# A change to a kernel

A Trainium2 kernel in raw Bass. Each change is traced through the code before it is run; then its result is given, and at the end why.

## The inputs

From the reference program:

~~~python
kernel_name = 'mk_hybrid_d1_jaxref_r8_c8f875'
~~~

The reference program's inputs, by name, type and shape:

~~~text
L0_attn_a_query: float32 [4, 256, 256]
L0_attn_a_w_q: float32 [256, 2048]
L0_attn_a_b_q: float32 [2048]
L0_attn_a_w_k: float32 [256, 2048]
L0_attn_a_b_k: float32 [2048]
L0_attn_a_w_v: float32 [256, 2048]
L0_attn_a_b_v: float32 [2048]
L0_attn_a_w_o: float32 [2048, 256]
L0_attn_a_b_o: float32 [256]
L0_attn_b_Wq: float32 [2048, 256]
L0_attn_b_Wk: float32 [2048, 256]
L0_attn_b_Wv: float32 [2048, 256]
L0_attn_b_Wg: float32 [2048, 256]
L0_attn_b_Wo: float32 [256, 2048]
L0_attn_b_Ws1: float32 [16, 256]
L0_attn_b_Ws2: float32 [1024, 16]
L0_attn_b_bs2: float32 [1024]
L0_attn_b_g_norm_weight: float32 [128]
L0_ffn_weight: int8 [256, 256]
L0_ffn_w_scale: float32 [256, 1]
L0_ffn_bias: float32 [256]
~~~

## The kernel

This version passes the check below. Parts that the changes do not touch are left out, as marked.

~~~python
from contextlib import ExitStack
import concourse.bass as bass
from concourse import mybir
F32 = mybir.dt.float32
F32R = mybir.dt.float32r
BF16 = mybir.dt.bfloat16
F16 = mybir.dt.float16
I8 = mybir.dt.int8
ALU = mybir.AluOpType
ACT = mybir.ActivationFunctionType
AX = mybir.AxisListType
P = 128
B, T, D = 4, 256, 256
HEADS = 16
PAIRS = HEADS // 2
TILES = B * T // P
C = D // P
HALF = B * T // 2
HT = TILES // 2
# ... lines 20 to 26 stand in the diff
RMS_EPS = 1e-5
QUANT_EPS = 1e-7
CLAMP = 32.0
ROUND = 12582912.0
K_ID, K_ZERO, K_NEG, K_TRI, K_COS, K_SIN, K_QCOS, K_QSIN, K_END = 0, 128, 256, 384, 768, 1024, 1280, 1536, 1792
A_TASKS = ["q0", "q1", "k0", "k1", "v0", "v1", "v2", "v3"]
B_TASKS = ["s", "q0", "q1", "z", "k0", "k1", "c0", "c1", "c2", "et", "c3"]
B_FILLS = [[0, 1, 2, 3, 4, 5], [6, 7, None, 8, 9, 10]]
NA, NB = len(A_TASKS), len(B_TASKS)
def layer_kernel(nc, x_in, a_wq, a_bq, a_wk, a_bk, a_wv, a_bv, a_wo, a_bo,
                 b_wq, b_wk, b_wv, b_wg, b_wo, b_ws1, b_ws2, b_bs2, b_gw,
                 f_w, f_ws, f_bias, consts, out):
    with ExitStack() as ctx:
        def sb(name, shape, dt=F32):
            return ctx.enter_context(nc.sbuf_tensor(name, shape, dt))
        def sem(name):
            return ctx.enter_context(nc.semaphore(name))
        ps = ctx.enter_context(nc.psum_tensor("ps", [P, 8, 512], F32))
        PJ = [ps[:, 0, :], ps[:, 1, :]]
        W_ = [ps[:, 2, :], ps[:, 3, :]]
        X_ = [ps[:, 4, :], ps[:, 5, :]]
        O_ = ps[:, 6, :]
        Y_ = ps[:, 7, :]
        const = sb("const", [P, K_END])
        ident = const[:, K_ID:K_ID + P]
        tri3 = const[:, K_TRI:K_TRI + 384]
# ... lines 53 to 65 stand in the diff
        wo = sb("wo", [P, 2, D])
        wos = sb("wos", [P, 2, D])
        qT = sb("qT", [P, 2, B * T])
        kT = sb("kT", [P, 2, B * T])
# ... lines 70 to 79 left out
        accT = sb("accT", [P, C, B * T])
        bv_b = sb("bv_b", [P, HD])
        bo_b = sb("bo_b", [P, D])
        bq = sb("bq", [P, HEADS])
        bqs = sb("bqs", [P, HEADS])
        bk = sb("bk", [P, HEADS])
        negmax = sb("negmax", [P, 2, 2])
# ... lines 87 to 94 stand in the diff
        es_lo = sb("es_lo", [P, HALF], F32R)
        sums = sb("sums", [P, 2 * P], F32R)
# ... lines 97 to 102 stand in the diff
        ok = sb("ok", [P, 2, 2, M])
        okmax = sb("okmax", [P, 4])
        oke = sb("oke", [P, 2, 2, M])
        oksum = sb("oksum", [P, 4])
        okinv = sb("okinv", [P, 4])
        qp = sb("qp", [P, 2, 2 * M])
        z0 = sb("z0", [P, 2, T])
        og = sb("og", [P, 4 * P])
        osq = wv[:, :, :].rearrange("p c n -> p (c n)")
# ... lines 112 to 127 left out
        qbT = sb("qbT", [P, C, B * T], BF16)
        w8 = sb("w8", [P, C, D // 4], mybir.dt.int32)
        w8b = sb("w8b", [P, C, D], BF16)
# ... lines 131 to 134 left out
        x_ld = [sem("x_ld%d" % b) for b in range(B)]
        const_ld = sem("const_ld")
        table_ld = sem("table_ld")
        bias_ld = sem("bias_ld")
        small_ld = sem("small_ld")
        cast_done = sem("cast_done")
# ... lines 141 to 147 stand in the diff
                self.stats, self.mv, self.eps, self.rstd, self.xn = (
                    sem(n + x) for x in ("stats", "mv", "eps", "rstd", "xn"))
        class Transposed:
            def __init__(self, n):
                self.tr_ps, self.hi, self.lo = (sem(n + x) for x in ("tr_ps", "hi", "lo"))
        class Ffn:
            def __init__(self, n, banks):
                self.amax, self.sc, self.rs, self.qm, self.qb, self.tr, self.qT, self.ps, self.y, self.y16, self.acc = (
                    sem(n + x) for x in ("amax", "sc", "rs", "qm", "qb", "tr", "qT", "ps", "y", "y16", "acc"))
                self.banks = banks
        norms = [Norm("ln%d_" % k) for k in range(4)]
        xts = [Transposed("xt%d_" % m) for m in range(2)]
# ... lines 160 to 167 stand in the diff
                self.score_ps, self.o_ps, self.y_ps, self.y_acc = (sem(n + x) for x in ("score_ps", "o_ps", "y_ps", "y_acc"))
                self.oT = sem(n + "oT")
                self.o_hi, self.o_lo, self.wo_hi, self.wo_lo = (sem(n + x) for x in ("o_hi", "o_lo", "wo_hi", "wo_lo"))
        a, b_ = Phase("a_"), Phase("b_")
        a_masked, a_max, a_exp, a_rinv, a_norm, a_pt_ps, a_pt = (sem("a_" + n) for n in ("masked", "max", "exp", "rinv", "norm", "pt_ps", "pt"))
        (b_es, b_es_hi, b_es_lo, b_sums, b_rotmul, b_rotcos, b_recip_done, b_rope, b_sc, b_okps, b_okn, b_okmax, b_oksub, b_okexp, b_oksum, b_okinv, b_qp1,
         b_qp, b_qt_ps, b_z, b_w2_ps, b_w2, b_oss, b_oms, b_orms, b_og0, b_og, b_ogt_ps, b_gt,
         b_wos) = (sem("b_" + n) for n in (
# ... lines 176 to 189 left out
        def _(sp):
            xv = x_in.rearrange("(n p) d -> p n d", p=P)
            sp.dma_start(acc[:, 0:2, :], xv[:, 0:2, :]).then_inc(x_ld[0], 16)
            sp.dma_start(const[:, 0:K_TRI], consts[:, 0:K_TRI]).then_inc(const_ld, 16)
            def load_qk(ph, wq_d, wk_d, cols):
                sp.dma_start(w_raw[:, 0, :, :], wq_d.rearrange("(c p) n -> p c n", p=P)[:, :, cols]).then_inc(ph.wqk_ld, 16)
                sp.dma_start(w_raw[:, 1, :, :], wk_d.rearrange("(c p) n -> p c n", p=P)[:, :, cols]).then_inc(ph.wqk_ld, 16)
            def load_v(cols):
                sp.dma_start(wv[:, :, :], a_wv.rearrange("(c p) n -> p c n", p=P)[:, :, cols]).then_inc(a.wv_ld, 16)
            def load_vg(cols):
                for o, w_d in ((0, b_wv), (2 * P, b_wg)):
                    sp.dma_start(wc[:, :, o:o + 2 * P], w_d.rearrange("(c p) n -> p c n", p=P)[:, :, cols]
                                 ).then_inc(b_.wv_ld, 16)
            def load_o(ph, wo_d, rows):
                sp.dma_start(wo[:, :, :], wo_d[rows, :].rearrange("(h p) n -> p h n", p=P)).then_inc(ph.wo_ld, 16)
            pair0 = slice(0, 2 * P)
            sp.dma_start(acc[:, 2:4, :], xv[:, 2:4, :]).then_inc(x_ld[1], 16)
            load_qk(a, a_wq, a_wk, pair0)
            for b in (2, 3):
                sp.dma_start(acc[:, 2 * b:2 * b + 2, :], xv[:, 2 * b:2 * b + 2, :]).then_inc(x_ld[b], 16)
            sp.dma_start(bq[:, :], a_bq).then_inc(bias_ld, 16)
            sp.dma_start(bk[:, :], a_bk).then_inc(bias_ld, 16)
            sp.dma_start(bv_b[:, :], a_bv.rearrange("(o n) -> o n", o=1).to_broadcast([P, HD])).then_inc(bias_ld, 16)
            sp.dma_start(bo_b[:, :], a_bo.rearrange("(o n) -> o n", o=1).to_broadcast([P, D])).then_inc(bias_ld, 16)
            load_v(pair0)
            load_o(a, a_wo, pair0)
            sp.dma_start(w8[:, :, :], f_w.rearrange("(c p) n -> p c n", p=P)).then_inc(small_ld, 16)
            sp.dma_start(ws_b[:, :], f_ws.rearrange("n o -> o n").to_broadcast([P, D])).then_inc(small_ld, 16)
# ... lines 218 to 232 stand in the diff
            sp.wait_ge(a.w_lo, a.splits * PAIRS)
            load_qk(b_, b_wq, b_wk, pair0)
            load_vg(pair0)
            sp.wait_ge(a.y_ps, B * PAIRS + 1)
            load_o(b_, b_wo, pair0)
            with sp.Fori(1, PAIRS) as i:
                cols = bass.ds(i * (2 * P), 2 * P)
                sp.wait_ge(b_.w_lo, b_.splits * i)
                load_qk(b_, b_wq, b_wk, cols)
                load_vg(cols)
                sp.wait_ge(b_.wo_hi, i)
                load_o(b_, b_wo, cols)
            ov = out.rearrange("(n p) d -> p n d", p=P)
            for b in range(B):
                sp.wait_ge(ffns[1].acc, b + 1)
                sp.dma_start(ov[:, 2 * b:2 * b + 2, :], acc[:, 2 * b:2 * b + 2, :]).then_inc(out_st, 16)
            sp.wait_ge(out_st, 16 * B)
        @block.gpsimd
# ... lines 251 to 260 stand in the diff
                g.tensor_scalar(var8[:, two], mv[:, two, 1], LN_EPS, None, ALU.add).then_inc(n.eps, 1)
                pool.wait_ge(n.eps, b + 1)
# ... lines 263 to 269 stand in the diff
                g.tensor_tensor(wo_lo[:, :, :], raw[:, :, :], wo_hi[:, :, :].bitcast(F32), ALU.subtract).then_inc(ph.wo_lo, 1)
            def ffn_add(f, b):
                two = slice(2 * b, 2 * b + 2)
                pool.wait_ge(ffns[f].y16, b + 1)
                g.tensor_tensor(acc[:, two, :], acc[:, two, :], y16[:, 2 * (b % 2):2 * (b % 2) + 2, :], ALU.add).then_inc(ffns[f].acc, 1)
            pool.wait_ge(init_done, 1)
            for b in range(B):
                ln_rsqrt(0, b)
# ... lines 278 to 283 stand in the diff
                return g.memset(accT[:, :, :], 0.0)
            g.memset(oT_hi[:, 1, :, :].bitcast(F32), 0.0)
            g.memset(oT_lo[:, 1, :, :].bitcast(F32), 0.0)
            zero_outputs()
            pool.wait_ge(norms[0].xn, TILES)
# ... lines 289 to 298 stand in the diff
            split_tail(b_, 0, 1)
            ln_rsqrt(1, 2)
            ffn_add(0, 0)
            ln_rsqrt(2, 0)
# ... lines 303 to 305 left out
            split_tail(b_, 0, 2)
            pool.wait_ge(a.y_acc, y_count(B - 1))
            zero_outputs().then_inc(b_.y_acc, 1)
            def rope_mul(n, m, k):
# ... lines 310 to 312 left out
                g.tensor_tensor(ap, ap, const[:, col:col + T].unsqueeze(1).to_broadcast([P, 2, T]), ALU.mult
                                ).then_inc(b_rotmul, 1)
            def exp_tail(phase, half):
                pool.wait_ge(b_es_hi, phase + 1)
                g.tensor_tensor(es_lo[:, :].rearrange("p (t m) -> p t m", t=HT), es[:, HT * half:HT * half + HT, :],
                                es_hi[:, :].bitcast(F32).rearrange("p (t m) -> p t m", t=HT), ALU.subtract).then_inc(b_es_lo, 1)
            def rms(x):
                pool.wait_ge(b_oss, x + 1)
                g.tensor_tensor(oms[:, :], oss[:, :], eps4[:, :], ALU.add).then_inc(b_oms, 1)
# ... lines 322 to 327 left out
            def b_body(i, last):
                x = i * B
                for b in range(B):
# ... lines 331 to 351 left out
                    if b == 2 and not last:
                        split_tail(b_, i + 1, 2)
# ... lines 354 to 357 left out
                    if b == 1 and not last:
                        split_tail(b_, i + 1, 1)
# ... lines 360 to 375 left out
            ffn_add(1, 2)
        @block.scalar
        def _(act):
            s = nc.scalar
# ... lines 380 to 392 stand in the diff
                s.activation(qbT[:, :, b * T:(b + 1) * T],
                             ps[:, ffns[f].banks[b], 0:D].bitcast(BF16).rearrange("p (c t) -> p c t", c=C), ACT.Copy
# ... lines 395 to 401 stand in the diff
            transposed(0, 1, 3)
            act.wait_ge(bias_ld, 16 * 4)
            s.activation(bqs[:, :], bq[:, :], ACT.Copy, scale=SCALE).then_inc(cast_done, 1)
            act.wait_ge(cast_done, 2)
            def a_qk(n, name, pair, half):
                bank, count, done = n
                m, h = "qk".index(name[0]), int(name[1])
                act.wait_ge(a.proj_ps, done)
                dst = (qT, kT)[m][:, h, half * HALF:(half + 1) * HALF]
                bias = (bqs, bk)[m][:, bass.ds(pair * 2 + h, 1)]
                s.activation(dst, PJ[bank], ACT.Identity, bias=bias, scale=(SCALE, 1.0)[m]).then_inc(a.proj_evac[bank], 1)
            def a_exp_step(x):
                for h in range(2):
                    act.wait_ge(a_max, 2 * x + h + 1)
                    for r, (lo, hi) in enumerate(((0, P), (P, 3 * P))):
                        last = s.activation(wt[:, h, lo:hi], wt[:, h, lo:hi], ACT.Exp, bias=negmax[:, h, r:r + 1],
                                            scale=(1.0, -1.0)[r], accum_out=rowsum[:, h, r:r + 1])
                    last.then_inc(a_exp, 1)
            def a_body(i, last):
                x = i * B
                for b in range(B):
                    rest = not (last and b >= 2)
                    half, pair = 1 - b // 2, i + b // 2
                    def fill(f):
                        k = 4 * b + f
                        if rest and b % 2 == 0:
                            bank, before = task(NA, i, k)
                            a_qk((bank, before, 2 * NA * i + NA + k + 1), A_TASKS[f], pair, half)
                    for h in range(2):
# ... lines 431 to 436 stand in the diff
                    if not (last and b == B - 1):
                        a_exp_step(x + b + 1)
                    act.wait_ge(a.o_ps, x + b + 1)
                    src = O_.rearrange("p (h t) -> p h t", h=2)
                    if last:
                        s.activation(oT, src, ACT.Copy).then_inc(a.oT, 1)
                    else:
                        s.activation(oT_hi[:, b // 2, :, (b % 2) * T:(b % 2 + 1) * T], src, ACT.Copy).then_inc(a.o_hi, 1)
                    if last and b == 2:
                        act.wait_ge(a.proj_ps, 2 * NA * PAIRS)
                        split_head(b_, 0, 0)
                        split_head(b_, 0, 1)
                    if last and b == 3:
                        split_head(b_, 0, 2)
# ... lines 451 to 454 left out
                    if b == 0 and not last:
                        for m in range(2):
                            act.wait_ge(a.proj_ps, 2 * NA * i + NA + 2 * m + 2)
                            split_head(a, i + 1, m)
            for f in range(4):
                a_qk((f % 2, f // 2, f + 1), A_TASKS[f], 0, 0)
# ... lines 461 to 468 stand in the diff
                a_body(i, False)
            a_body(PAIRS - 1, True)
            act.wait_ge(table_ld, 16)
# ... lines 472 to 477 stand in the diff
            def b_task(n, name, j, half, phase, recips=None):
                bank, count, done = n
                tl = slice(HT * half, HT * (half + 1))
                if name == "s":
                    act.wait_ge(b_.proj_evac[bank], count + 1)
                    s.activation(es[:, tl, :], clip.rearrange("p (t m) -> p t m", t=HT), ACT.Exp).then_inc(b_es, 1)
                    act.wait_ge(b_es, phase + 1)
                    s.activation(es_hi[:, :].rearrange("p (t m) -> p t m", t=HT), es[:, tl, :], ACT.Copy).then_inc(b_es_hi, 1)
                elif name[0] in "qk":
                    k = int(name[1])
                    act.wait_ge(b_.proj_ps, done)
                    if j >= 0:
                        act.wait_ge(b_rope, j)
                    s.activation(rot[:, k, :], PJ[bank], ACT.Copy)
                    s.activation(rot_s[0:M, k, :], PJ[bank][M:P, :], ACT.Copy)
                    s.activation(rot_s[M:P, k, :], PJ[bank][0:M, :], ACT.Copy).then_inc(b_.proj_evac[bank], 1)
                elif name == "z":
                    act.wait_ge(b_.proj_ps, done)
                    if recips is not None:
                        act.wait_ge(b_recip_done, recips)
                    s.activation(zs[:, :], PJ[bank], ACT.Copy).then_inc(b_.proj_evac[bank], 1)
                elif name == "et":
                    act.wait_ge(b_.proj_ps, done)
                    s.activation(esT[:, half * HALF:(half + 1) * HALF], PJ[bank], ACT.Copy).then_inc(b_.proj_evac[bank], 1)
                elif name[0] == "c":
                    k = int(name[1])
                    act.wait_ge(b_.proj_ps, done)
                    s.activation(v[:, HT * half + k, :], PJ[bank][:, 0:2 * P], ACT.Copy)
                    s.activation(gt[:, k % 2, :], PJ[bank][:, 2 * P:4 * P], ACT.Tanh, scale=0.5).then_inc(b_gt, 1)
# ... lines 507 to 509 left out
            def b_body(i, last):
                x = i * B
                for b in range(B):
# ... lines 513 to 531 left out
                    if b == 0:
                        act.wait_ge(b_.wo_ld, i * 16 + 16)
                        s.activation(wos[:, :, :], wo[:, :, :], ACT.Copy, scale=gwh[:, 0:1]).then_inc(b_wos, 1)
                    if b == 2 and not last:
                        act.wait_ge(b_.proj_ps, 2 * NB * i + 2 * NB)
# ... lines 537 to 540 left out
                    if b == 1 and not last:
                        s.activation(wo_hi[:, :, :], wo[:, :, :], ACT.Copy, scale=gwh[:, 0:1]).then_inc(b_.wo_hi, 1)
                    t(1 if first else 7)
                    if b == 1 and not last:
                        act.wait_ge(b_.proj_ps, 2 * NB * i + NB + 6)
                        split_head(b_, i + 1, 0)
# ... lines 547 to 549 left out
                    for k in range(4):
                        cols = slice(k * P, (k + 1) * P)
                        ins = s.activation(osq[:, cols], O_[:, cols], ACT.Square, scale=float(P) ** -0.5,
                                           accum_out=oss[:, k:k + 1])
                    ins.then_inc(b_oss, 1)
                    if b == 1 and not last:
                        split_head(b_, i + 1, 1)
# ... lines 557 to 562 left out
                    src = X_[1].rearrange("p (h t) -> p h t", h=2)
                    if last:
                        s.activation(oT, src, ACT.Copy).then_inc(b_.oT, 1)
                    else:
                        s.activation(oT_hi[:, b // 2, :, (b % 2) * T:(b % 2 + 1) * T], src, ACT.Copy).then_inc(b_.o_hi, 1)
                    if not (last and b == B - 1):
                        b_okexp_step(x + b + 1)
                    if not first:
                        t(9)
                    if first:
# ... lines 573 to 579 stand in the diff
                b_task((j % 2, j // 2, j + 1), name, rr, 0, 0)
                if name == "s":
                    ffn_copy(0, 3)
                if name == "c0":
                    transposed(1, 2, ffns[0].banks[2])
                if name == "c1":
                    transposed(1, 3, ffns[0].banks[3])
# ... lines 587 to 597 left out
        def _(dve):
# ... lines 599 to 607 left out
            def ln_scale(k, b):
                dve.wait_ge(norms[k].rstd, b + 1)
                for t in (2 * b, 2 * b + 1):
                    d.tensor_scalar(xn[:, t, :], acc[:, t, :], mv[:, t, 0:1], rstd[:, t:t + 1],
                                    ALU.subtract, ALU.mult).then_inc(norms[k].xn, 1)
            def tail(m, b, bank):
                cols = slice(b * T, (b + 1) * T)
                dve.wait_ge(xts[m].hi, b + 1)
                d.tensor_tensor(xT_lo[:, :, cols], ps[:, bank, :].rearrange("p (c t) -> p c t", c=C),
                                xT_hi[:, :, cols].bitcast(F32), ALU.subtract).then_inc(xts[m].lo, 1)
            def ffn_quant(f, b):
# ... lines 619 to 628 left out
                for t in (2 * b, 2 * b + 1):
                    d.tensor_scalar(qm[:, t % 2, :], xn[:, t, :], qrs[:, t:t + 1], ROUND, ALU.mult, ALU.add).then_inc(F.qm, 1)
# ... lines 631 to 633 left out
                d.tensor_scalar(qb[:, 2 * (b % 2):2 * (b % 2) + 2, :], qm[:, :, :], ROUND, None, ALU.subtract).then_inc(F.qb, 1)
            def ffn_out(f, b):
                F = ffns[f]
                dve.wait_ge(F.ps, b + 1)
                if b >= 1:
                    dve.wait_ge(F.y16, b)
                for t in (2 * b, 2 * b + 1):
                    ins = d.scalar_tensor_tensor(out=y32[:, t % 2, :], in0=ps[:, F.banks[b], (t % 2) * D:(t % 2 + 1) * D],
# ... lines 642 to 646 left out
                d.tensor_tensor(y16[:, 2 * (b % 2):2 * (b % 2) + 2, :], y32[:, :, :], fb_b[:, :].unsqueeze(1).to_broadcast([P, 2, D]),
                                ALU.add).then_inc(F.y16, 1)
# ... lines 649 to 652 left out
            for b in range(2, B):
                ln_stats(0, b, x_ld[b], 16)
            for b in range(B):
                tail(0, b, 2 + b)
# ... lines 657 to 664 stand in the diff
                d.tensor_tensor(v[:, HT * half + f, :], PJ[bank][:, 0:2 * P], bv_b[:, bass.ds(pair * (2 * P), 2 * P)],
                                ALU.add).then_inc(a.proj_evac[bank], 1)
            def a_max_step(x):
                for h in range(2):
                    dve.wait_ge(a.score_ps, 2 * x + h + 1)
                    d.tensor_tensor(wt[:, h, 0:P], W_[h][:, 0:P], const[:, K_NEG:K_NEG + P], ALU.add).then_inc(a_masked, 1)
                    d.tensor_tensor_reduce(wt[:, h, P:3 * P], W_[h][:, P:3 * P], const[:, K_ZERO:K_ZERO + 2 * P], -1.0, 3e38,
                                           ALU.add, ALU.min, negmax[:, h, 1:2])
                    dve.wait_ge(a_masked, 2 * x + h + 1)
                    d.tensor_reduce(negmax[:, h, 0:1], wt[:, h, 0:P], AX.X, ALU.max, negate=True).then_inc(a_max, 1)
            def a_norm_step(x):
# ... lines 676 to 678 left out
                for h in range(2):
                    dve.wait_ge(a_rinv, 2 * x + h + 1)
                    for r, (lo, hi) in enumerate(((0, P), (P, 3 * P))):
                        ins = d.tensor_scalar(wt[:, h, lo:hi], wt[:, h, lo:hi], rinv[:, h, r:r + 1], None, ALU.mult)
                    ins.then_inc(a_norm, 1)
            def out_tail(ph, x, b, bank):
                half, cols = b // 2, slice((b % 2) * T, (b % 2 + 1) * T)
                dve.wait_ge(ph.o_hi, x + 1)
                d.tensor_tensor(oT_lo[:, half, :, cols], bank.rearrange("p (h t) -> p h t", h=2),
                                oT_hi[:, half, :, cols].bitcast(F32), ALU.subtract).then_inc(ph.o_lo, 1)
            def add_group(ph, x, b):
                c, half = group(b)
                cols = slice(half * HALF, (half + 1) * HALF)
                dve.wait_ge(ph.y_ps, x + 1)
                d.tensor_tensor(accT[:, c, cols], Y_, accT[:, c, cols], ALU.add).then_inc(ph.y_acc, 1)
            def add_y(ph, x, b):
                dve.wait_ge(ph.y_ps, x + 2)
                d.tensor_tensor(acc[:, 2 * b:2 * b + 2, :], Y_.rearrange("p (t n) -> p t n", t=2),
                                acc[:, 2 * b:2 * b + 2, :], ALU.add).then_inc(ph.y_acc, 1)
            def a_body(i, last):
                x = i * B
                for b in range(B):
                    rest = not (last and b >= 2)
                    half, pair = 1 - b // 2, i + b // 2
# ... lines 703 to 736 left out
                    if last and b == 3:
                        ln_stats(2, 0, ffns[0].acc, 1)
                        ffn_out(0, 1)
            a_max_step(0)
            dve.wait_ge(bias_ld, 16 * 4)
            for f in range(4):
                n = 4 + f
                a_v((n % 2, n // 2, n + 1), f, 0, 0)
                if f == 0:
                    a_norm_step(0)
            with dve.Fori(0, PAIRS - 1) as i:
                a_body(i, False)
            a_body(PAIRS - 1, True)
            ln_stats(1, 3, a.y_acc, y_count(3))
            ln_stats(2, 1, ffns[0].acc, 2)
            ln_scale(2, 0)
            ln_scale(2, 1)
            ln_scale(1, 2)
# ... lines 755 to 760 stand in the diff
                dve.wait_ge(b_.proj_evac[n[0]], n[1] + 1)
                col = (K_QCOS, K_COS)[m]
                ap = rot[:, k, :].rearrange("p (b t) -> p b t", b=2)
                d.tensor_tensor(ap, ap, const[:, col:col + T].unsqueeze(1).to_broadcast([P, 2, T]), ALU.mult
                                ).then_inc(b_rotcos, 1)
            def b_rope_add(r1, k, m, half):
                dve.wait_ge(b_rotcos, r1)
                dve.wait_ge(b_rotmul, r1)
                d.tensor_tensor((qT, kT)[m][:, k, half * HALF:(half + 1) * HALF], rot[:, k, :], rot_s[:, k, :],
                                ALU.add).then_inc(b_rope, 1)
            def b_clip_s(n, phase):
                bank, before, done = n
                dve.wait_ge(b_.proj_ps, done)
                d.tensor_scalar(clip, PJ[bank], -CLAMP, CLAMP, ALU.max, ALU.min).then_inc(b_.proj_evac[bank], 1)
            def b_recip(n, half, k):
                if n is not None:
                    dve.wait_ge(b_.proj_evac[n[0]], n[1] + 1)
                d.reciprocal(enz[:, HT * half + k, :], zs[:, k * P:(k + 1) * P]).then_inc(b_recip_done, 1)
            def b_gate(n, phase, k, half):
                dve.wait_ge(b_gt, HT * phase + k + 1)
                d.scalar_tensor_tensor(out=G[:, HT * half + k, :], in0=gt[:, k % 2, :], scalar=1.0,
                                       in1=PJ[n[0]][:, 2 * P:4 * P], op0=ALU.add, op1=ALU.mult
                                       ).then_inc(b_.proj_evac[n[0]], 1)
            def b_mask(dst, src, ready, count, done):
                dve.wait_ge(ready, count)
                d.tensor_tensor(dst, src[:, 0:384], tri3, ALU.mult).then_inc(done, 1)
# ... lines 787 to 789 left out
            def b_okn_max(x, b, phase):
                dve.wait_ge(b_recip_done, HT * phase + 2 * (b % 2) + 2)
# ... lines 792 to 800 left out
                d.tensor_tensor(oke[:, :, :, :].rearrange("p t h m -> p (t h) m"), ok[:, :, :, :].rearrange("p t h m -> p (t h) m"),
                                okmax[:, :].unsqueeze(2).to_broadcast([P, 4, M]), ALU.add).then_inc(b_oksub, 1)
            def b_slots(x):
# ... lines 804 to 811 left out
                d.tensor_tensor(ap, ap, okinv[:, :].unsqueeze(2).to_broadcast([P, 4, M]), ALU.mult).then_inc(b_qp, 1)
            def b_body(i, last):
                x = i * B
                for b in range(B):
# ... lines 816 to 862 left out
                    d.tensor_tensor(og[:, :].rearrange("p (a n) -> p a n", a=4), og[:, :].rearrange("p (a n) -> p a n", a=4),
                                    orms[:, :].unsqueeze(2).to_broadcast([P, 4, P]), ALU.mult).then_inc(b_og, 1)
# ... lines 865 to 898 left out
            ln_stats(2, 2, ffns[0].acc, 3)
            b_rope_add(2, 1, 0, 0)
            ln_stats(2, 3, ffns[0].acc, 4)
# ... lines 902 to 908 left out
            ln_scale(2, 3)
            b_gate(n0(6), 0, 0, 0)
            tail(1, 2, ffns[0].banks[2])
            b_gate(n0(7), 0, 1, 0)
# ... lines 913 to 921 stand in the diff
            ln_stats(3, 3, b_.y_acc, y_count(3))
            ffn_out(1, 2)
            ln_scale(3, 3)
            ffn_quant(1, 3)
            ffn_out(1, 3)
            dve.wait_ge(ffns[1].y16, B)
            dve.wait_ge(ffns[1].acc, B - 1)
            d.tensor_tensor(acc[:, TILES - 2:TILES, :], acc[:, TILES - 2:TILES, :], y16[:, 2:4, :], ALU.add).then_inc(ffns[1].acc, 1)
        @block.tensor
        def _(pe):
            mm, tr = nc.tensor.matmul, nc.tensor.transpose
            def transpose_x(m, b, bank):
                pe.wait_ge(norms[2 * m].xn, 2 * b + 2)
                for c in range(C):
                    for t in range(2):
                        o = (2 * c + t) * P
                        ins = tr(ps[:, bank, o:o + P], xn[:, 2 * b + t, c * P:(c + 1) * P], ident)
                ins.then_inc(xts[m].tr_ps, 1)
            def ffn_transpose(f, b, ready=None):
                F = ffns[f]
                pe.wait_ge(F.qb, b + 1)
                if ready is not None:
                    pe.wait_ge(*ready)
                dst = ps[:, F.banks[b], 0:D].bitcast(BF16)
                for c in range(C):
# ... lines 947 to 950 left out
            def ffn_product(f, b):
                F = ffns[f]
                pe.wait_ge(F.qT, b + 1)
                for t in range(2):
                    for c in range(C):
                        o = (2 * b + t) * P
                        ins = mm(ps[:, F.banks[b], t * D:(t + 1) * D], qbT[:, c, o:o + P], w8b[:, c, :],
                                 start=(c == 0), stop=(c == C - 1))
# ... lines 959 to 967 stand in the diff
                if not (isinstance(before, int) and before == 0):
                    pe.wait_ge(ph.proj_evac[bank], before)
            def proj_qk(ph, n, name, pair, half):
                m, h = "qk".index(name[0]), int(name[1])
                if h == 0:
                    pe.wait_ge(ph.w_lo, pair * ph.splits + m + 1)
                cols = slice(half * HALF, (half + 1) * HALF)
                terms = [(c, w, x) for c in range(C) for w, x in ((w_hi, xT_hi), (w_hi, xT_lo), (w_lo, xT_hi))]
# ... lines 976 to 984 stand in the diff
                name = A_TASKS[f]
                if name[0] in "qk":
# ... lines 987 to 994 stand in the diff
                t0 = b * T
                for h in range(2):
                    if not (isinstance(x, int) and x == 0):
                        pe.wait_ge(a_max, 2 * x + h - 1)
                    for r, (lo, hi) in enumerate(((0, P), (P, 3 * P))):
                        ins = mm(W_[h][:, lo:hi], qT[:, h, t0 + r * P:t0 + (r + 1) * P], kT[:, h, t0:t0 + hi - lo],
                                 start=True, stop=True)
                    ins.then_inc(a.score_ps, 1)
            def a_body(i, last):
                x = i * B
                for b in range(B):
                    rest = not (last and b >= 2)
                    half, pair = 1 - b // 2, i + b // 2
                    def fill(f):
                        if rest:
                            bank, before = task(NA, i, 4 * b + f)
                            a_task((bank, before, None), f + 4 * (b % 2), pair, half)
                    for h in range(2):
                        pe.wait_ge(a_norm, 2 * (x + b) + h + 1)
                        for dst, src in ((0, 0), (P, P), (2 * P, 2 * P)):
                            ins = tr(X_[h][:, dst:dst + P], wt[:, h, src:src + P], ident)
# ... lines 1016 to 1019 left out
                    if not (last and b == B - 1):
                        nb = (b + 1) % B
                        kk = {0: -8 + 2, 1: 2, 2: 2, 3: 8 + 2}[b]
                        a_scores(x + b + 1, nb, [evacuated(task(NA, i, kk + u)) for u in range(2)])
# ... lines 1024 to 1048 left out
                    if last and b == 2:
                        for bank in range(2):
                            pe.wait_ge(a.proj_evac[bank], NA * PAIRS)
# ... lines 1052 to 1054 left out
            def out_group(ph, i, b):
                x = i * B + b
                c, half = group(b)
                pe.wait_ge(ph.y_acc, x + 1)
                if b == 1:
                    pe.wait_ge(ph.wo_lo, i + 1)
                if b % 2 == 1:
                    pe.wait_ge(ph.o_hi, x + 1)
# ... lines 1063 to 1065 left out
                if b % 2 == 1:
                    pe.wait_ge(ph.o_lo, x + 1)
                for h in range(2):
                    ins = mm(Y_, wo_hi[:, h, c * P:(c + 1) * P], oT_lo[:, half, h, :], start=False, stop=(h == 1))
                ins.then_inc(ph.y_ps, 1)
            def out_proj(ph, b, w):
                pe.wait_ge(ph.oT, b + 1)
                pe.wait_ge(ph.y_acc, y_count(b) - 1)
                for t in range(2):
                    tile = slice((2 * b + t) * P, (2 * b + t + 1) * P)
                    for h in range(2):
                        mm(Y_[:, t * D:(t + 1) * D], oT[:, h, t * P:(t + 1) * P], w[:, h, :], start=(h == 0), stop=False)
                    for c in range(C):
                        o = t * D + c * P
                        ins = mm(Y_[:, o:o + P], accT[:, c, tile], ident, start=False, stop=(c == C - 1))
                ins.then_inc(ph.y_ps, 1)
            pe.wait_ge(const_ld, 16)
            transpose_x(0, 0, 2)
            transpose_x(0, 1, 3)
            pe.wait_ge(xts[0].lo, 2)
            for j in range(NA):
# ... lines 1087 to 1089 left out
                if j == 4:
                    pe.wait_ge(xts[0].lo, 4)
                    a_scores(0, 0, [(0, 2), (1, 2)])
                a_task((j % 2, j // 2, None), j, 0, 0)
            with pe.Fori(0, PAIRS - 1) as i:
                a_body(i, False)
            a_body(PAIRS - 1, True)
# ... lines 1097 to 1115 stand in the diff
                elif name == "z":
                    pe.wait_ge(b_es_lo, phase + 1)
                    by_tile = lambda ap: ap.rearrange("p (b t m) -> p b t m", b=2, t=2)
                    for part in (es_hi, es_lo):
                        mm(PJ[bank], sums[:, 0:P], part[:, :], start=(part is es_hi), stop=False)
                        ins = mm(by_tile(PJ[bank])[:, :, 1, :], sums[:, P:2 * P], by_tile(part[:, :])[:, :, 0, :],
                                 start=False, stop=(part is es_lo))
                    ins.then_inc(b_.proj_ps, 1)
                elif name == "et":
                    for t in range(HT):
                        ins = tr(PJ[bank][:, t * P:(t + 1) * P], es[:, HT * half + t, :], ident)
                    ins.then_inc(b_.proj_ps, 1)
                else:
                    k = int(name[1])
                    if k == 0:
                        pe.wait_ge(b_.w_lo, pair * b_.splits + 3)
                    for c in range(C):
                        vg_chunk(bank, k, half, c)
            def vg_chunk(bank, k, half, c):
                tile = slice((HT * half + k) * P, (HT * half + k + 1) * P)
                for t, (x, w) in enumerate(((xT_hi, wc_hi), (xT_hi, wc_lo), (xT_lo, wc_hi))):
                    ins = mm(PJ[bank], x[:, c, tile], w[:, c, :], start=(c == 0 and t == 0), stop=(c == C - 1 and t == 2))
                if c == C - 1:
                    ins.then_inc(b_.proj_ps, 1)
# ... lines 1140 to 1159 left out
            def b_body(i, last):
                x = i * B
                for b in range(B):
                    rest = not (last and b >= 2)
                    first = b % 2 == 0
                    half, pair = 1 - b // 2, i + b // 2
# ... lines 1166 to 1258 left out
            pe.wait_ge(s1_done, 4)
# ... lines 1260 to 1304 left out
~~~

## The check

Each version is built for the chip and then run in the instruction-level simulator with its race detector on. The run must end, and the outputs must be finite and agree with the reference within bounds. A version can fail by a data race, a semaphore race, a deadlock, NaN or inf, wrong values, a read of memory that it has not written, or a refusal by the build. The simulator fills memory that was never written with NaN and refuses most reads of bytes that still belong to an earlier tile.

## Change 1, to the kernel above

~~~diff
--- before.py
+++ after.py
@@ -20,7 +20,8 @@
 HD = HEADS * P
 M = 64
 RANK = 16
-BIAS_ROW = 32
+QUAD = 32
+STACK = 3 * QUAD
 SCALE = float(P) ** -0.5
 MASKED = -1e10
 LN_EPS = 1e-5
@@ -53,13 +54,14 @@
         ident_bf = sb("ident_bf", [P, P], BF16)
         acc = sb("acc", [P, TILES, D])
         xn = sb("xn", [P, TILES, D])
-        xT = sb("xT", [P, C, B * T])
         xT_hi = sb("xT_hi", [P, C, B * T], F32R)
         xT_lo = sb("xT_lo", [P, C, B * T], F32R)
         w_raw = sb("w_raw", [P, 2, C, 2 * P])
         w_hi = sb("w_hi", [P, 2, C, 2 * P], F32R)
         w_lo = sb("w_lo", [P, 2, C, 2 * P], F32R)
         wv = sb("wv", [P, C, 2 * P])
+        wv_hi = sb("wv_hi", [P, C, 2 * P], F32R)
+        wv_lo = sb("wv_lo", [P, C, 2 * P], F32R)
         wc = sb("wc", [P, C, 4 * P])
         wc_hi = sb("wc_hi", [P, C, 4 * P], F32R)
         wc_lo = sb("wc_lo", [P, C, 4 * P], F32R)
@@ -87,8 +89,11 @@
         rowsum = sb("rowsum", [P, 2, 2])
         rinv = sb("rinv", [P, 2, 2])
         ws1 = sb("ws1", [P, C, RANK])
-        s1 = sb("s1", [P, B * T])
-        ws2 = sb("ws2", [P, HEADS * M])
+        ws1_hi = sb("ws1_hi", [P, C, 3, 32], F32R)
+        ws1_lo = sb("ws1_lo", [P, C, 3, 32], F32R)
+        s1b = sb("s1b", [P, 1])
+        s1s = sb("s1s", [P, B * T], F32R)
+        ws2s = sb("ws2s", [P, HEADS * M], F32R)
         rot = sb("rot", [P, 2, HALF])
         rot_s = sb("rot_s", [P, 2, HALF])
         es_hi = sb("es_hi", [P, HALF], F32R)
@@ -97,6 +102,7 @@
         zs = sb("zs", [P, HALF])
         es = sb("es", [P, TILES, 2 * M])
         esT = sb("esT", [P, B * T])
+        ws2 = esT[:, :]
         enz = sb("enz", [P, TILES, 2 * M])
         gt = sb("gt", [P, 2, 2 * P])
         G = bv_b[:, :].rearrange("p (t n) -> p t n", t=TILES)
@@ -141,7 +147,10 @@
         gwh_done = sem("gwh_done")
         init_done = sem("init_done")
         ones_done = sem("ones_done")
-        s1_ps, s1_done = sem("s1_ps"), sem("s1_done")
+        z0_done = sem("z0_done")
+        s1_ps, s1_hi, s1_done = sem("s1_ps"), sem("s1_hi"), sem("s1_done")
+        ws1_hi_done, ws1_done = sem("ws1_hi_done"), sem("ws1_done")
+        ws2_hi_done, ws2_done = sem("ws2_hi_done"), sem("ws2_done")
         out_st = sem("out_st")
         class Norm:
             def __init__(self, n):
@@ -160,8 +169,9 @@
         ffns = [Ffn("f0_", (0, 1, 6, 7)), Ffn("f1_", (0, 1, 0, 1))]
         class Phase:
             def __init__(self, n):
+                self.name = n
                 self.wqk_ld, self.wv_ld, self.wo_ld = (sem(n + x) for x in ("wqk_ld", "wv_ld", "wo_ld"))
-                self.splits = {"a_": 2, "b_": 3}[n]
+                self.splits = 3
                 self.w_hi, self.w_lo = sem(n + "w_hi"), sem(n + "w_lo")
                 self.proj_ps = sem(n + "proj_ps")
                 self.proj_evac = [sem(n + "proj_evac0"), sem(n + "proj_evac1")]
@@ -218,15 +228,17 @@
             sp.dma_start(fb_b[:, :], f_bias.rearrange("(o n) -> o n", o=1).to_broadcast([P, D])).then_inc(small_ld, 16)
             sp.dma_start(ws1[:, :, :], b_ws1.rearrange("(c p) n -> p c n", p=P)).then_inc(small_ld, 16)
             sp.dma_start(gw[:, :], b_gw.rearrange("(p o) -> p o", o=1)).then_inc(small_ld, 16)
-            sp.wait_ge(init_done, 5)
-            sp.dma_start(ws2[0:RANK, :], b_ws2).then_inc(small_ld, 16)
-            sp.dma_start(ws2[BIAS_ROW:BIAS_ROW + 1, :], b_bs2.rearrange("(o n) -> o n", o=1)).then_inc(small_ld, 16)
+            sp.wait_ge(init_done, 2)
+            for q in range(3):
+                sp.dma_start(ws2[q * QUAD:q * QUAD + RANK, :], b_ws2).then_inc(small_ld, 16)
+            for q in (0, 2):
+                bias_row = q * QUAD + RANK
+                sp.dma_start(ws2[bias_row:bias_row + 1, :], b_bs2.rearrange("(o n) -> o n", o=1)).then_inc(small_ld, 16)
             sp.dma_start(const[:, K_TRI:K_END], consts[:, K_TRI:K_END]).then_inc(table_ld, 16)
             with sp.Fori(1, PAIRS) as i:
                 cols = bass.ds(i * (2 * P), 2 * P)
                 sp.wait_ge(a.w_lo, a.splits * i)
                 load_qk(a, a_wq, a_wk, cols)
-                sp.wait_ge(a.proj_ps, 2 * NA * i)
                 load_v(cols)
                 sp.wait_ge(a.wo_lo, i)
                 load_o(a, a_wo, cols)
@@ -251,10 +263,11 @@
         def _(pool):
             g = nc.gpsimd
             g.memset(minus_half[:, :], -0.5).then_inc(init_done, 1)
-            g.memset(s1[:, :], 0.0).then_inc(init_done, 1)
+            g.memset(ws2[:, :], 0.0).then_inc(init_done, 1)
             g.memset(eps4[:, :], RMS_EPS).then_inc(init_done, 1)
-            g.memset(ws2[:, :], 0.0).then_inc(init_done, 1)
-            g.memset(z0[:, :, :], 0.0).then_inc(init_done, 1)
+            g.memset(ws1_hi[:, :, :, :].bitcast(F32), 0.0).then_inc(init_done, 1)
+            g.memset(ws1_lo[:, :, :, :].bitcast(F32), 0.0).then_inc(init_done, 1)
+            g.memset(z0[:, :, :], 0.0).then_inc(z0_done, 1)
             def ln_rsqrt(k, b):
                 n, two = norms[k], slice(2 * b, 2 * b + 2)
                 pool.wait_ge(n.mv, 2 * b + 2)
@@ -263,7 +276,8 @@
                 g.tensor_tensor(rstd[:, two], var8[:, two], minus_half[:, two], ALU.pow).then_inc(n.rstd, 1)
             def split_tail(ph, n, m):
                 pool.wait_ge(ph.w_hi, ph.splits * n + m + 1)
-                raw, hi, lo = (wc, wc_hi, wc_lo) if m == 2 else (w[:, m, :, :] for w in (w_raw, w_hi, w_lo))
+                value = {"a_": (wv, wv_hi, wv_lo), "b_": (wc, wc_hi, wc_lo)}[ph.name]
+                raw, hi, lo = value if m == 2 else (w[:, m, :, :] for w in (w_raw, w_hi, w_lo))
                 g.tensor_tensor(lo[:, :, :], raw[:, :, :], hi[:, :, :].bitcast(F32), ALU.subtract).then_inc(ph.w_lo, 1)
             def split_out_tail(ph, n, raw):
                 pool.wait_ge(ph.wo_hi, n + 1)
@@ -278,6 +292,7 @@
                 if b == 1:
                     split_tail(a, 0, 0)
             split_tail(a, 0, 1)
+            split_tail(a, 0, 2)
             def zero_outputs():
                 g.memset(wo_hi[:, :, :].bitcast(F32), 0.0)
                 g.memset(wo_lo[:, :, :].bitcast(F32), 0.0)
@@ -289,10 +304,18 @@
             pool.wait_ge(bias_ld, 16 * 4)
             g.tensor_tensor(acc[:, :, :], acc[:, :, :], bo_b[:, :].unsqueeze(1).to_broadcast([P, TILES, D]), ALU.add
                             ).then_inc(a.y_acc, 1)
+            pool.wait_ge(ws1_hi_done, 1)
+            dup = ws1[:, :, :].unsqueeze(2).to_broadcast([P, C, 3, RANK])
+            g.tensor_tensor(ws1_lo[:, :, :, 0:RANK], dup, ws1_hi[:, :, :, 0:RANK].bitcast(F32), ALU.subtract
+                            ).then_inc(ws1_done, 1)
+            pool.wait_ge(ws2_hi_done, 1)
+            low = slice(2 * QUAD, 3 * QUAD)
+            g.tensor_tensor(ws2s[low, :], ws2[low, :], ws2s[low, :].bitcast(F32), ALU.subtract).then_inc(ws2_done, 1)
             with pool.Fori(0, PAIRS - 1) as i:
                 split_tail(a, i + 1, 0)
                 split_tail(a, i + 1, 1)
                 split_out_tail(a, i, wo)
+                split_tail(a, i + 1, 2)
             ln_rsqrt(1, 0)
             ln_rsqrt(1, 1)
             split_tail(b_, 0, 0)
@@ -380,13 +403,19 @@
             act.wait_ge(const_ld, 16)
             s.activation(ident_bf[:, :], ident, ACT.Copy).then_inc(cast_done, 1)
             def split_head(ph, n, m):
-                act.wait_ge(ph.wv_ld if m == 2 else ph.wqk_ld, n * 32 + 32)
-                raw, hi = (wc[:, :, :], wc_hi[:, :, :]) if m == 2 else (w_raw[:, m, :, :], w_hi[:, m, :, :])
+                if m < 2:
+                    act.wait_ge(ph.wqk_ld, n * 32 + 32)
+                    raw, hi = w_raw[:, m, :, :], w_hi[:, m, :, :]
+                elif ph is a:
+                    act.wait_ge(a.wv_ld, n * 16 + 16)
+                    raw, hi = wv[:, :, :], wv_hi[:, :, :]
+                else:
+                    act.wait_ge(b_.wv_ld, n * 32 + 32)
+                    raw, hi = wc[:, :, :], wc_hi[:, :, :]
                 s.activation(hi, raw, ACT.Copy).then_inc(ph.w_hi, 1)
             def transposed(m, b, bank):
                 act.wait_ge(xts[m].tr_ps, b + 1)
                 src, cols = ps[:, bank, :].rearrange("p (c t) -> p c t", c=C), slice(b * T, (b + 1) * T)
-                s.activation(xT[:, :, cols], src, ACT.Copy)
                 s.activation(xT_hi[:, :, cols], src, ACT.Copy).then_inc(xts[m].hi, 1)
             def ffn_copy(f, b):
                 act.wait_ge(ffns[f].tr, b + 1)
@@ -395,7 +424,8 @@
                              ).then_inc(ffns[f].qT, 1)
             def s1_copy(b):
                 act.wait_ge(s1_ps, b + 1)
-                s.activation(s1[0:RANK, b * T:(b + 1) * T], ps[0:RANK, ffns[0].banks[b], 0:T], ACT.Copy).then_inc(s1_done, 1)
+                s.activation(s1s[0:STACK, b * T:(b + 1) * T], ps[0:STACK, ffns[0].banks[b], 0:T], ACT.Identity,
+                             bias=s1b[0:STACK, :]).then_inc(s1_hi, 1)
             split_head(a, 0, 0)
             split_head(a, 0, 1)
             transposed(0, 0, 2)
@@ -431,6 +461,9 @@
                         act.wait_ge(a_pt_ps, 2 * (x + b) + h + 1)
                         s.activation(wt2[:, h, :], X_[h][:, 0:384], ACT.Copy).then_inc(a_pt, 1)
                         fill(h)
+                    if b == 2 and not last:
+                        act.wait_ge(a.proj_ps, 2 * NA * i + 2 * NA)
+                        split_head(a, i + 1, 2)
                     if b == 1 and not last:
                         act.wait_ge(a.wo_ld, i * 16 + 16)
                         s.activation(wo_hi[:, :, :], wo[:, :, :], ACT.Copy).then_inc(a.wo_hi, 1)
@@ -461,8 +494,14 @@
                 if f == 0:
                     transposed(0, 2, 4)
                     transposed(0, 3, 5)
+                if f == 1:
+                    split_head(a, 0, 2)
             a_exp_step(0)
-            act.wait_ge(small_ld, 16 * 7)
+            act.wait_ge(small_ld, 16 * 10)
+            act.wait_ge(init_done, 5)
+            s.activation(ws1_hi[:, :, :, 0:RANK], ws1[:, :, :].unsqueeze(2).to_broadcast([P, C, 3, RANK]), ACT.Copy
+                         ).then_inc(ws1_hi_done, 1)
+            s.activation(ws2s[0:STACK, :], ws2[0:STACK, :], ACT.Copy).then_inc(ws2_hi_done, 1)
             s.activation(w8b[:, :, :], w8[:, :, :].bitcast(I8), ACT.Copy).then_inc(cast_done, 1)
             s.activation(gwh[:, :], gw[:, :], ACT.Copy, scale=0.5).then_inc(gwh_done, 1)
             with act.Fori(0, PAIRS - 1) as i:
@@ -472,6 +511,7 @@
             s.activation(sums[:, :], const[:, K_TRI:K_TRI + 2 * P], ACT.Copy).then_inc(b_sums, 1)
             transposed(1, 0, ffns[0].banks[0])
             transposed(1, 1, ffns[0].banks[1])
+            act.wait_ge(ones_done, 1)
             s1_copy(0)
             s1_copy(1)
             ffn_copy(0, 2)
@@ -573,7 +613,7 @@
                         t(4)
                     if last and b == 2:
                         ffn_copy(1, 0)
-            act.wait_ge(init_done, 5)
+            act.wait_ge(z0_done, 1)
             act.wait_ge(gwh_done, 1)
             for j, name in enumerate(B_TASKS[:-1]):
                 rr = {"k0": 1, "k1": 2}.get(name, -1)
@@ -657,8 +697,14 @@
                 if b == 1:
                     ln_scale(0, 2)
                     ln_scale(0, 3)
-            dve.wait_ge(init_done, 2)
-            d.memset(s1[BIAS_ROW:BIAS_ROW + 1, :], 1.0).then_inc(ones_done, 1)
+            dve.wait_ge(const_ld, 16)
+            d.tensor_tensor(s1b[:, :], const[:, K_ID + RANK:K_ID + RANK + 1],
+                            const[:, K_ID + 2 * QUAD + RANK:K_ID + 2 * QUAD + RANK + 1], ALU.add).then_inc(ones_done, 1)
+            def s1_tail(b):
+                dve.wait_ge(s1_hi, b + 1)
+                low, cols = slice(QUAD, QUAD + RANK), slice(b * T, (b + 1) * T)
+                d.tensor_tensor(s1s[low, cols], ps[low, ffns[0].banks[b], 0:T], s1s[low, cols].bitcast(F32),
+                                ALU.subtract).then_inc(s1_done, 1)
             def a_v(n, f, pair, half):
                 bank, before, done = n
                 dve.wait_ge(a.proj_ps, done)
@@ -755,6 +801,8 @@
             tail(1, 0, ffns[0].banks[0])
             ffn_quant(0, 2)
             tail(1, 1, ffns[0].banks[1])
+            s1_tail(0)
+            s1_tail(1)
             ln_scale(1, 3)
             ffn_quant(0, 3)
             def b_rope_cos(n, k, m):
@@ -913,9 +961,11 @@
             b_scores(0)
             tail(1, 3, ffns[0].banks[3])
             b_gate(n0(8), 0, 2, 0)
+            s1_tail(2)
             b_okn_max(0, 0, 0)
             b_slots(0)
             b_recip(None, 0, 2)
+            s1_tail(3)
             with dve.Fori(0, PAIRS - 1) as i:
                 b_body(i, False)
             b_body(PAIRS - 1, True)
@@ -959,9 +1009,10 @@
                 ins.then_inc(F.ps, 1)
             def s1_product(b):
                 pe.wait_ge(xts[1].lo, b + 1)
-                for c in range(C):
-                    ins = mm(ps[0:RANK, ffns[0].banks[b], 0:T], ws1[:, c, :], xT[:, c, b * T:(b + 1) * T],
-                             start=(c == 0), stop=(c == C - 1))
+                terms = [(c, w, x) for c in range(C) for w, x in ((ws1_hi, xT_hi), (ws1_hi, xT_lo), (ws1_lo, xT_hi))]
+                for t, (c, w, x) in enumerate(terms):
+                    ins = mm(ps[0:STACK, ffns[0].banks[b], 0:T], w[:, c, :, :].rearrange("p q r -> p (q r)"),
+                             x[:, c, b * T:(b + 1) * T], start=(t == 0), stop=(t == len(terms) - 1))
                 ins.then_inc(s1_ps, 1)
             def free(ph, n):
                 bank, before, _ = n
@@ -976,9 +1027,11 @@
                 for t, (c, w, x) in enumerate(terms):
                     ins = mm(PJ[n[0]], w[:, m, c, h * P:(h + 1) * P], x[:, c, cols], start=(t == 0), stop=(t == len(terms) - 1))
                 ins.then_inc(ph.proj_ps, 1)
-            def proj_tile(bank_ap, w, tile):
-                for c in range(C):
-                    ins = mm(bank_ap, xT[:, c, tile * P:(tile + 1) * P], w[:, c, :], start=(c == 0), stop=(c == C - 1))
+            def proj_v(bank_ap, tile):
+                cols = slice(tile * P, (tile + 1) * P)
+                terms = [(c, x, w) for c in range(C) for x, w in ((xT_hi, wv_hi), (xT_hi, wv_lo), (xT_lo, wv_hi))]
+                for t, (c, x, w) in enumerate(terms):
+                    ins = mm(bank_ap, x[:, c, cols], w[:, c, :], start=(t == 0), stop=(t == len(terms) - 1))
                 return ins
             def a_task(n, f, pair, half):
                 free(a, n)
@@ -987,8 +1040,8 @@
                     proj_qk(a, n, name, pair, half)
                 else:
                     if name == "v0":
-                        pe.wait_ge(a.wv_ld, pair * 16 + 16)
-                    proj_tile(PJ[n[0]][:, 0:2 * P], wv, HT * half + int(name[1])).then_inc(a.proj_ps, 1)
+                        pe.wait_ge(a.w_lo, pair * a.splits + 3)
+                    proj_v(PJ[n[0]][:, 0:2 * P], HT * half + int(name[1])).then_inc(a.proj_ps, 1)
             def a_scores(x, b, keys_ready):
                 for bank, count in keys_ready:
                     pe.wait_ge(a.proj_evac[bank], count)
@@ -1097,19 +1150,20 @@
             ffn_product(0, 1)
             transpose_x(1, 0, ffns[0].banks[0])
             transpose_x(1, 1, ffns[0].banks[1])
+            pe.wait_ge(ws1_done, 1)
             s1_product(0)
             s1_product(1)
             ffn_transpose(0, 2)
             pe.wait_ge(s1_done, 2)
-            pe.wait_ge(ones_done, 1)
+            pe.wait_ge(ws2_done, 1)
             def b_task(n, j, pair, half, phase):
                 free(b_, n)
                 name, bank = B_TASKS[j], n[0]
                 if name == "s":
                     for t in range(HT):
                         tile = HT * half + t
-                        ins = mm(PJ[bank][:, t * P:(t + 1) * P], s1[:, tile * P:(tile + 1) * P],
-                                 ws2[:, bass.ds(pair * P, P)], start=True, stop=True)
+                        ins = mm(PJ[bank][:, t * P:(t + 1) * P], s1s[0:STACK, tile * P:(tile + 1) * P],
+                                 ws2s[0:STACK, bass.ds(pair * P, P)], start=True, stop=True)
                     ins.then_inc(b_.proj_ps, 1)
                 elif name[0] in "qk":
                     proj_qk(b_, n, name, pair, half)
~~~

### Trace

1. Hunks in order.
- Constants: `QUAD=32`, `STACK=96` replace `BIAS_ROW`.
- `xT` goes; `wv_hi`, `wv_lo` (F32R) come.
- `s1` and the tensor `ws2` go; `ws1_hi`, `ws1_lo` [P,2,3,32], `s1b`, `s1s`, `ws2s` come.
- `ws2` becomes an alias of `esT`.
- New semaphores `z0_done`, `s1_hi`, `ws1_hi_done`, `ws1_done`, `ws2_hi_done`, `ws2_done`.
- `a.splits` 2 to 3.
- SP: waits `init_done` 2, five DMAs into `ws2`; the `a.proj_ps` wait before `load_v` goes.
- Pool: memsets reordered; `split_tail` handles `wv`; `ws1_lo` and `ws2s[64:96]` tails; `split_tail(a, ·, 2)`.
- ACT: `split_head` for `wv`; `s1_copy` into `s1s[0:96]`; `small_ld` 160; `ws1_hi`, `ws2s` copies; `ones_done`, `z0_done` waits.
- DVE: `s1b`; `s1_tail(0..3)`.
- PE: `s1_product` with six terms, `proj_v`, "v0" waits `a.w_lo`, "s" reads 96 rows.

2. Space per partition. Removed: `xT` 8192, `s1` 4096, `ws2` 4096 bytes. Added: 2048+2048+768+768+4+4096+4096 = 13828. The total shrinks. Six more semaphores: counting printed names gives 140, below the 256 on the core that the Trainium skill (Trainium Kernel Development and Optimization) states, of which some are reserved.

3. `small_ld`. Increments: `w8`, `ws_b`, `fb_b`, `ws1`, `gw`, three `ws2` blocks, two bias rows = 10 DMAs = 160. ACT waits `16 * 10`, the full count. Destinations are rows 0-15, 32-47, 64-79, 16 and 80, disjoint. Other waits on `small_ld`, if any, are in lines left out.

4. `init_done`. Five increments, all from Pool: `minus_half` 1, `ws2` 2, `eps4` 3, `ws1_hi` 4, `ws1_lo` 5. SP needs the `ws2` memset: value 2, correct. ACT needs the `ws1_hi` memset: it waits 5. `z0` moved to `z0_done`, and ACT's later wait moved with it. `ws1_lo` is rewritten by Pool after `ws1_hi_done`, which follows ACT's wait on 5, so the memset is complete.

5. Count of `a.w_hi` and `a.w_lo`. ACT order: (0,0), (0,1), (0,2) at `f == 1` give 1, 2, 3. Trip i: `b == 0` gives (i+1,0), (i+1,1) = 3i+4, 3i+5; `b == 2` gives 3i+6. Pool waits `3n+m+1`: 4, 5, 6 for i=0; 22, 23, 24 for i=6. `sp.wait_ge(a.w_lo, a.splits * PAIRS)` = 24 is reached. `proj_qk` waits `3·pair+m+1`; "v0" waits `3·pair+3`. All agree.

6. Is `load_v` safe without the `a.proj_ps` wait? Readers of raw `wv` in phase a are now `split_head(a,n,2)` and `split_tail(a,n,2)`. SP trip i waits `a.w_lo >= 3i`, which is the tail of pair i-1, m=2, and that tail waited on its head. i=1 waits 3, i=7 waits 21. Both reads are finished. `a.wv_ld` waits `16n+16` with one DMA in flight per value. `osq` aliases `wv` and is written by ACT in phase b, after `split_head(b_,0,0)`, whose load followed `a.w_lo >= 24`.

7. Are `wv_hi`, `wv_lo` overwritten while PE reads them? PE tasks: prologue 1-8 (pair 0, half 0); trip i counts 16i+9 to 16i+24: b=0,1 are pair i half 1, with v tasks at 16i+13 to 16i+16; b=2 is q/k of pair i+1; b=3 is v of pair i+1. ACT waits `a.proj_ps >= 16i+16` before `split_head(a,i+1,2)`: exactly the last v task of pair i. Pool's `wv_lo` write follows through `a.w_hi`. That wait is the closing line.

8. Cycle over the new waits? PE "v0" at b=3 needs `a.w_lo` 3i+6. Pool first passes `split_out_tail(a,i)`, fed by ACT at b=1. ACT's head at b=2 needs `a.wv_ld` 16i+32, from SP trip i+1, which needs only `a.w_lo >= 3i+3` and `a.wo_lo >= i` from the trip before. The same SP wait releases `load_qk` for ACT's b=0 of trip i; 3i+3 arose in b=2 of trip i-1 or in the prologue. In the prologue `split_tail(a,0,2)` stands after all four `ln_rsqrt(0,·)`, so `transposed(0,2..3)` does not depend on it. Pool's waits on `ws1_hi_done`, `ws2_hi_done` follow `a.w_lo` 3; ACT sets them after `a_exp_step(0)`, which needs PE's `a_scores(0)`, issued before "v0". No cycle appears.

9. `s1_tail` placement. It needs `s1_hi`, from `s1_ps`, from `xts[1].lo`, which DVE raises earlier with `tail(1,0)`, `tail(1,1)`; for b=3, `tail(1,3)` precedes. PE's `ffn_transpose(0,2)` needs `ffn_quant(0,2)`, earlier on DVE. `s1_done` still totals 4. The positions of `s1_copy(2)`, `s1_copy(3)` and `s1_product(2..3)` are left out.

10. PSUM banks 0 and 1. `s1_product(0)` overwrites bank 0 after `xts[1].lo >= 1`, which follows both readers of the transpose. ACT reads it, DVE reads after `s1_hi`, so the two do not overlap on one bank; `s1_tail(0)` on bank 0 may run beside `s1_copy(1)` on bank 1, different banks. The Trainium skill (PSUM — Partial Sum Buffer) makes a collision a matter of one bank and quadrant. PE reuses `PJ` after `s1_done >= 2`, now raised by the last reader. For banks 6 and 7 (`O_`, `Y_`) the printed guard is `pe.wait_ge(s1_done, 4)`, whose surroundings are left out; `s1_done` now rises later than both readers, so the wait covers more than before.

11. Alias `ws2`/`esT`. Last read is Pool's tail, `ws2_done`. The first `esT` write is ACT's "et", after a `b_.proj_ps` increment that PE issues after `pe.wait_ge(ws2_done, 1)`. `esT` was not read in phase a in any printed line.

12. Written bytes. `ws2` is wholly memset. `ws2s[0:96]` and `s1s[0:96]` are written in full; PE reads only `0:STACK`. `ws1_hi`/`ws1_lo` columns 16-31 hold zeros. All 96 PSUM rows are matmul outputs, `start` on the first term. `s1b` is written after `const_ld`; ACT waits `ones_done`.

13. Values. PSUM rows 0-15, 32-47, 64-79 each hold s1; the rest 0. `s1b` is identity column 16 plus column 80: 1 on partitions 16 and 80. `s1s`: hi and 1, lo in 32-47, hi and 1. `ws2s`: hi and bias hi, hi, lo and bias lo. The sum is hi·hi + lo·hi + hi·lo + bias. `proj_v` mirrors this split.

14. Operands. Pool touches SBUF only; its tail starts at partition 64 for all three operands. `s1_tail` has one PSUM input and starts at 32 throughout. Matmuls pair F32R with F32R, M=96 or K=96 from partition 0, N 256 or 128. The broadcast patterns have three free dims. Whether the builder accepts a 96-column F32R weight, the Trainium skill does not say.

15. Weighing. Counts, orders and values agree on the printed lines. The riskiest new access is the ACT rewrite of `wv_hi` inside the loop, closed by `act.wait_ge(a.proj_ps, 2 * NA * i + 2 * NA)`. Residual risk lies in the unseen placement around banks 6 and 7 and in build acceptance of the 96-row operands. The forecast is a pass.

Verdict before the run: it passes the check (chance of passing: 66 in 100).

### Result

The version failed with a data race.

~~~text
RaceCondition: Serialization hazard (Pool instruction with Q7 core 4 reading SBUF partitions 64-79 then Pool instruction with Q7 core 0 reading SBUF partitions 64-79): the earlier instruction is Pool instruction #29 and engine Pool is only synchronized with Pool instructions through #21 when the current instruction issues; two Q7 cores both reading, or both writing, the same 16 SBUF partitions at the same time can corrupt data and hang the Pool engine (seen on trn2 hardware). Make the Pool engine wait for the earlier instruction's completion before it issues the current one.
Earlier instruction:
I-180 :  PL TensorTensor wait:S[ws1_hi_done]>=1 out=[dt.float32r@ws1_lo_set:[[192, 128], [32, 6], [1, 16]]] in=[dt.float32@ws1_set:[[32, 128], [16, 2], [0, 3], [1, 16]], dt.float32@ws1_hi_set:[[192, 128], [32, 6], [1, 16]]] op=AluOpType.subtract  update:S[ws1_done]++1
Current instruction:
I-182 :  PL TensorTensor wait:S[ws2_hi_done]>=1 out=[dt.float32r@ws2s_set+65536:[[1024, 32], [1, 1024]]] in=[dt.float32@esT_set+65536:[[1024, 32], [1, 1024]], dt.float32@ws2s_set+65536:[[1024, 32], [1, 1024]]] op=AluOpType.subtract  update:S[ws2_done]++1
~~~

## Trying a fix

The message names two Pool instructions. I-180, number 29, is the `ws1_lo` subtraction: it starts at partition 0, so Q7 core 4 reads partitions 64-79. I-182 is the `ws2s[low, :]` subtraction with `low = slice(2 * QUAD, 3 * QUAD)`: it starts at partition 64, so core 0 reads 64-79. Pool waits only for ACT's `ws2_hi_done`, which says nothing of number 29; its own synchronization stops at 21. The change's line with `low` set this off. A repair can make Pool wait on `ws1_done` first. The same slip faces forward: `split_tail(a, i + 1, 0)` starts at partition 0 behind only `a.w_hi`, so with this subtraction on Pool a wait on `ws2_done` or an explicit drain must follow. Both semaphores already exist.

~~~diff
--- before.py
+++ after.py
@@ -309,7 +309,9 @@
             g.tensor_tensor(ws1_lo[:, :, :, 0:RANK], dup, ws1_hi[:, :, :, 0:RANK].bitcast(F32), ALU.subtract
                             ).then_inc(ws1_done, 1)
+            pool.wait_ge(ws1_done, 1)
             pool.wait_ge(ws2_hi_done, 1)
             low = slice(2 * QUAD, 3 * QUAD)
             g.tensor_tensor(ws2s[low, :], ws2[low, :], ws2s[low, :].bitcast(F32), ALU.subtract).then_inc(ws2_done, 1)
+            pool.wait_ge(ws2_done, 1)
             with pool.Fori(0, PAIRS - 1) as i:
                 split_tail(a, i + 1, 0)
~~~

Each core takes its Pool instructions in order, so completion of the `ws1_lo` subtraction also covers the earlier ones. The second wait keeps the loop's instructions off the shifted subtraction. Both waits rest on increments that Pool has already issued, so they add no cycle, count or space. What remains is a fault hidden behind the first, likely around `s1_tail(2)` and `s1_tail(3)`, whose partners on ACT and PE are left out. A pass is the likelier outcome. Chance of passing: 84 in 100.

The patched version passed the check.

The pass confirms that the two waits clear the reported hazard; the patched version was not run on a chip. They cure the fault by real order. No run tested the second wait alone. The patch gives up only the overlap between the `ws2s[low, :]` subtraction and its Pool neighbours. DVE, which already does the like subtraction in `s1_tail`, is another possible place for it. The second fault that the forecast guessed at in left-out lines did not show.

## Why change 1 failed

The rule that two Q7 cores may not both read, or both write, the same 16 partitions at once comes from the message. The Trainium skill (GPSIMD Engine Reference) states that consecutive Pool instructions are no barrier between cores. Before the change, the printed Pool instructions all spanned 128 partitions from 0, so each core kept to its own partitions and this hazard could not arise. The message reports corruption and hangs on trn2 hardware.

The trace in hindsight. Step 14 stopped short. Its sentence "Pool touches SBUF only; its tail starts at partition 64 for all three operands" is true, but it compares only the operands of one instruction with each other and leaves out which Q7 cores serve those partitions in the neighbouring Pool instructions. Step 8 visited the same lines only for a cycle, and step 11 only for the `esT` alias. No step compared the tail with the Pool instructions before and after it, neither of which was tied to it by a wait on `ws1_done` or `ws2_done`. The second pair, with `split_tail(a, i + 1, 0)`, was never reported by a run. The counts in steps 3, 4, 5 and 7 hold on recount. Step 15 was false where it said that the orders "agree on the printed lines": both missing waits can be seen there. It also ranked the rewrite of `wv_hi` riskiest; those lines stand unchanged in the patched version, which passed.

To carry over. The Q7 cores are counted from an operand's start partition. When a change adds a Pool compute instruction, compare its start partitions with those of the Pool instructions before and after it, not only the nearest ones. Where different cores would both read, or both write, the same 16 partitions, the later instruction must be ordered after the completion of the earlier one, even where the tensors differ. Pool instructions whose cores share no partitions in this way need no wait for this hazard. A wait on another engine's semaphore orders the pair only if that engine had waited, directly or through another engine, for something that shows the earlier Pool instruction complete, such as its own increment or that of a later Pool compute instruction.
